# Moving two more embedding tables from gather to one-hot matmul selection, and clearing the gather pause and landing lists

A Trainium2 kernel in raw Bass, reviewed for correctness before it was run.

## The reference

~~~python
import numpy as np
import jax
import jax.numpy as jnp
def _softmax(x, axis=-1):
    return jax.nn.softmax(x, axis=axis)
def _gelu(x):
    return jax.nn.gelu(x, approximate=True)
def _silu(x):
    return jax.nn.silu(x)
def _sigmoid(x):
    return jax.nn.sigmoid(x)
def _layernorm(x, axis=-1, eps=1e-05):
    m = jnp.mean(x, axis=axis, keepdims=True)
    v = jnp.var(x, axis=axis, keepdims=True)
    return (x - m) / jnp.sqrt(v + eps)
def _scatter_add(tgt, idx, src, axis=0):
    return tgt.at[idx].add(src)
def _segment_sum(src, seg, n):
    return jax.ops.segment_sum(src, seg, n)
kernel_name = 'mk_dlrm_tower_d1_rec_r8_55998f'
def setup_inputs(seed: int=0):
    np.random.seed(seed)
    _w = jnp.asarray
    def _rec_inputs():
        import jax
        import jax.numpy as jnp
        _tk = jax.random.key(seed)
        ids = jnp.stack([jax.random.randint(jax.random.fold_in(_tk, 200 + f), (512,), 0, v, jnp.int32) for f, v in enumerate([125000, 1250, 1000, 12500, 1000, 12500, 1250, 1000, 1250, 1000, 1000, 12500, 1000, 1000, 12500, 1000, 1250, 12500, 1250, 12500, 1250, 1000, 1000, 1000, 1250, 1000])], axis=1)
        tbl_0 = 0.05 * jax.random.normal(jax.random.fold_in(_tk, 500 + 0), (125000, 128), jnp.float32)
        tbl_1 = 0.05 * jax.random.normal(jax.random.fold_in(_tk, 500 + 1), (1250, 128), jnp.float32)
        tbl_2 = 0.05 * jax.random.normal(jax.random.fold_in(_tk, 500 + 2), (1000, 128), jnp.float32)
        tbl_3 = 0.05 * jax.random.normal(jax.random.fold_in(_tk, 500 + 3), (12500, 128), jnp.float32)
        tbl_4 = 0.05 * jax.random.normal(jax.random.fold_in(_tk, 500 + 4), (1000, 128), jnp.float32)
        tbl_5 = 0.05 * jax.random.normal(jax.random.fold_in(_tk, 500 + 5), (12500, 128), jnp.float32)
        tbl_6 = 0.05 * jax.random.normal(jax.random.fold_in(_tk, 500 + 6), (1250, 128), jnp.float32)
        tbl_7 = 0.05 * jax.random.normal(jax.random.fold_in(_tk, 500 + 7), (1000, 128), jnp.float32)
        tbl_8 = 0.05 * jax.random.normal(jax.random.fold_in(_tk, 500 + 8), (1250, 128), jnp.float32)
        tbl_9 = 0.05 * jax.random.normal(jax.random.fold_in(_tk, 500 + 9), (1000, 128), jnp.float32)
        tbl_10 = 0.05 * jax.random.normal(jax.random.fold_in(_tk, 500 + 10), (1000, 128), jnp.float32)
        tbl_11 = 0.05 * jax.random.normal(jax.random.fold_in(_tk, 500 + 11), (12500, 128), jnp.float32)
        tbl_12 = 0.05 * jax.random.normal(jax.random.fold_in(_tk, 500 + 12), (1000, 128), jnp.float32)
        tbl_13 = 0.05 * jax.random.normal(jax.random.fold_in(_tk, 500 + 13), (1000, 128), jnp.float32)
        tbl_14 = 0.05 * jax.random.normal(jax.random.fold_in(_tk, 500 + 14), (12500, 128), jnp.float32)
        tbl_15 = 0.05 * jax.random.normal(jax.random.fold_in(_tk, 500 + 15), (1000, 128), jnp.float32)
        tbl_16 = 0.05 * jax.random.normal(jax.random.fold_in(_tk, 500 + 16), (1250, 128), jnp.float32)
        tbl_17 = 0.05 * jax.random.normal(jax.random.fold_in(_tk, 500 + 17), (12500, 128), jnp.float32)
        tbl_18 = 0.05 * jax.random.normal(jax.random.fold_in(_tk, 500 + 18), (1250, 128), jnp.float32)
        tbl_19 = 0.05 * jax.random.normal(jax.random.fold_in(_tk, 500 + 19), (12500, 128), jnp.float32)
        tbl_20 = 0.05 * jax.random.normal(jax.random.fold_in(_tk, 500 + 20), (1250, 128), jnp.float32)
        tbl_21 = 0.05 * jax.random.normal(jax.random.fold_in(_tk, 500 + 21), (1000, 128), jnp.float32)
        tbl_22 = 0.05 * jax.random.normal(jax.random.fold_in(_tk, 500 + 22), (1000, 128), jnp.float32)
        tbl_23 = 0.05 * jax.random.normal(jax.random.fold_in(_tk, 500 + 23), (1000, 128), jnp.float32)
        tbl_24 = 0.05 * jax.random.normal(jax.random.fold_in(_tk, 500 + 24), (1250, 128), jnp.float32)
        tbl_25 = 0.05 * jax.random.normal(jax.random.fold_in(_tk, 500 + 25), (1000, 128), jnp.float32)
        _rk = jax.random.fold_in(_tk, 7)
        r_dense_features = -0.000520686 + 1.00062 * jax.random.normal(jax.random.fold_in(_rk, 101), (512, 128), jnp.float32)
        W_top1 = 0.0405887 * jax.random.normal(jax.random.fold_in(_tk, 801), (607, 512), jnp.float32)
        W_top2 = 0.0441942 * jax.random.normal(jax.random.fold_in(_tk, 802), (512, 256), jnp.float32)
        W_top3 = 0.0625 * jax.random.normal(jax.random.fold_in(_tk, 803), (256, 1), jnp.float32)
        b_top1 = jnp.zeros((512,), jnp.float32)
        b_top2 = jnp.zeros((256,), jnp.float32)
        return (r_dense_features, ids, tbl_0, tbl_1, tbl_2, tbl_3, tbl_4, tbl_5, tbl_6, tbl_7, tbl_8, tbl_9, tbl_10, tbl_11, tbl_12, tbl_13, tbl_14, tbl_15, tbl_16, tbl_17, tbl_18, tbl_19, tbl_20, tbl_21, tbl_22, tbl_23, tbl_24, tbl_25, W_top1, b_top1, W_top2, b_top2, W_top3)
    r_dense_features, ids, tbl_0, tbl_1, tbl_2, tbl_3, tbl_4, tbl_5, tbl_6, tbl_7, tbl_8, tbl_9, tbl_10, tbl_11, tbl_12, tbl_13, tbl_14, tbl_15, tbl_16, tbl_17, tbl_18, tbl_19, tbl_20, tbl_21, tbl_22, tbl_23, tbl_24, tbl_25, W_top1, b_top1, W_top2, b_top2, W_top3 = _rec_inputs()
    def _L0_rec_setup():
        import jax, jax.numpy as jnp
        import numpy as np
        F = 26
        N = F + 1
        _TRIU_I, _TRIU_J = np.triu_indices(N, k=1)
        key = jax.random.key(seed)
        k1, k2 = jax.random.split(key)
        B, D = (2048, 128)
        dense_features = jax.random.normal(k1, (B, D), dtype=jnp.float32)
        sparse_features = jax.random.normal(k2, (B, F, D), dtype=jnp.float32)
        return {'dense_features': dense_features, 'sparse_features': sparse_features}
    _L0_rec_all = _L0_rec_setup()
    _L0_rec_in = {k: v for k, v in _L0_rec_all.items() if k in ()}
    del _L0_rec_all
    return {'r_dense_features': r_dense_features, 'ids': ids, 'tbl_0': tbl_0, 'tbl_1': tbl_1, 'tbl_2': tbl_2, 'tbl_3': tbl_3, 'tbl_4': tbl_4, 'tbl_5': tbl_5, 'tbl_6': tbl_6, 'tbl_7': tbl_7, 'tbl_8': tbl_8, 'tbl_9': tbl_9, 'tbl_10': tbl_10, 'tbl_11': tbl_11, 'tbl_12': tbl_12, 'tbl_13': tbl_13, 'tbl_14': tbl_14, 'tbl_15': tbl_15, 'tbl_16': tbl_16, 'tbl_17': tbl_17, 'tbl_18': tbl_18, 'tbl_19': tbl_19, 'tbl_20': tbl_20, 'tbl_21': tbl_21, 'tbl_22': tbl_22, 'tbl_23': tbl_23, 'tbl_24': tbl_24, 'tbl_25': tbl_25, 'W_top1': W_top1, 'b_top1': b_top1, 'W_top2': W_top2, 'b_top2': b_top2, 'W_top3': W_top3}
def reference(r_dense_features, ids, tbl_0, tbl_1, tbl_2, tbl_3, tbl_4, tbl_5, tbl_6, tbl_7, tbl_8, tbl_9, tbl_10, tbl_11, tbl_12, tbl_13, tbl_14, tbl_15, tbl_16, tbl_17, tbl_18, tbl_19, tbl_20, tbl_21, tbl_22, tbl_23, tbl_24, tbl_25, W_top1, b_top1, W_top2, b_top2, W_top3):
    import jax
    import jax.numpy as jnp
    def _L0_rec_ref(dense_features, sparse_features):
        import jax, jax.numpy as jnp
        import numpy as np
        F = 26
        N = F + 1
        _TRIU_I, _TRIU_J = np.triu_indices(N, k=1)
        combined = jnp.concatenate([dense_features[:, None, :], sparse_features], axis=1)
        interactions = jnp.einsum('bnd,bmd->bnm', combined, combined)
        interactions_flat = interactions[:, _TRIU_I, _TRIU_J]
        return jnp.concatenate([dense_features, interactions_flat], axis=1)
    e = jnp.stack([tbl_0[ids[:, 0]], tbl_1[ids[:, 1]], tbl_2[ids[:, 2]], tbl_3[ids[:, 3]], tbl_4[ids[:, 4]], tbl_5[ids[:, 5]], tbl_6[ids[:, 6]], tbl_7[ids[:, 7]], tbl_8[ids[:, 8]], tbl_9[ids[:, 9]], tbl_10[ids[:, 10]], tbl_11[ids[:, 11]], tbl_12[ids[:, 12]], tbl_13[ids[:, 13]], tbl_14[ids[:, 14]], tbl_15[ids[:, 15]], tbl_16[ids[:, 16]], tbl_17[ids[:, 17]], tbl_18[ids[:, 18]], tbl_19[ids[:, 19]], tbl_20[ids[:, 20]], tbl_21[ids[:, 21]], tbl_22[ids[:, 22]], tbl_23[ids[:, 23]], tbl_24[ids[:, 24]], tbl_25[ids[:, 25]]], axis=1)
    z = _L0_rec_ref(r_dense_features, e)
    z = z.reshape(z.shape[0], -1)
    h = jnp.concatenate([z, r_dense_features], axis=1)
    h = jnp.maximum(h @ W_top1 + b_top1, 0.0)
    h = jnp.maximum(h @ W_top2 + b_top2, 0.0)
    y = h @ W_top3
    return y
_drawn_inputs = setup_inputs
def setup_inputs(seed=0):
    import zlib
    import numpy as np
    out = dict(_drawn_inputs(seed))
    spreads = {'b_top1': (0.0, 0.1), 'b_top2': (0.0, 0.1)}
    factors = {}
    for name, (base, spread) in spreads.items():
        noise = np.random.default_rng([zlib.crc32(name.encode()), seed]).standard_normal(out[name].shape)
        drawn = base * np.exp(spread * noise) if base else spread * noise
        out[name] = jnp.asarray(drawn.astype(out[name].dtype))
    for name, factor in factors.items():
        out[name] = (out[name] * factor).astype(out[name].dtype)
    return out
~~~

## The kernel before

This version passed the check below.

~~~python
from contextlib import ExitStack
import concourse.bass as bass
import numpy as np
from concourse import mybir
F32 = mybir.dt.float32
F32R = mybir.dt.float32r
I32 = mybir.dt.int32
U32 = mybir.dt.uint32
ALU = mybir.AluOpType
ACT = mybir.ActivationFunctionType
P = 128
BATCH = 512
TILES = BATCH // P
DIM = 128
NUM_TABLES = 26
NODES = NUM_TABLES + 1
SLOTS = 32
QUAD = 32
TABLE_ROWS = [125000, 1250, 1000, 12500, 1000, 12500, 1250, 1000, 1250, 1000, 1000, 12500, 1000,
              1000, 12500, 1000, 1250, 12500, 1250, 12500, 1250, 1000, 1000, 1000, 1250, 1000]
FULL_CHUNKS = 8
ACT_CHUNK = FULL_CHUNKS - 1
LONG_CHUNKS = 2
NUM_PICKED = 14
PAIRS = NUM_PICKED // 2
SHORT_ROWS = P * FULL_CHUNKS
BY_ROWS = sorted((f for f, rows in enumerate(TABLE_ROWS) if rows <= P * (FULL_CHUNKS + LONG_CHUNKS)),
                 key=lambda f: TABLE_ROWS[f])[:NUM_PICKED]
LONG = [f for f in BY_ROWS if TABLE_ROWS[f] > SHORT_ROWS]
PICKED = LONG + [f for f in BY_ROWS if f not in LONG]
PASSES = []
for pair in range(PAIRS):
    if 2 * pair < len(LONG):
        PASSES.append((pair, SHORT_ROWS, LONG_CHUNKS, True, False))
        PASSES.append((pair, 0, FULL_CHUNKS, False, True))
    else:
        PASSES.append((pair, 0, FULL_CHUNKS, True, True))
NP = len(PASSES)
CHUNKS_OF = [n for _, _, n, _, _ in PASSES]
DVE_CHUNKS = [min(n, ACT_CHUNK) for n in CHUNKS_OF]
ACT_CHUNKS = [n - d for n, d in zip(CHUNKS_OF, DVE_CHUNKS)]
CHUNKS_BEFORE = [sum(CHUNKS_OF[:p]) for p in range(NP + 1)]
DVE_BEFORE = [sum(DVE_CHUNKS[:p]) for p in range(NP + 1)]
ACT_BEFORE = [sum(ACT_CHUNKS[:p]) for p in range(NP + 1)]
LAST_PASS = [max(p for p in range(NP) if PASSES[p][0] == pair) for pair in range(PAIRS)]
FIRST_PASS = [min(p for p in range(NP) if PASSES[p][0] == pair) for pair in range(PAIRS)]
GATHERED = [f for f in range(NUM_TABLES) if f not in PICKED]
NODE_AT = [0] + [1 + f for f in PICKED + GATHERED]
FIRST_GATHERED = 1 + NUM_PICKED
IDS_RING = 2
PASS_RING = 3
TABLE_RING = 2 * PASS_RING
GROUPS = [range(s, min(s + 4, len(GATHERED))) for s in range(0, len(GATHERED), 4)]
NG = len(GROUPS)
GATHER_RING = 3
PICK_TURNS = {NP - 3: [(0, 0)], NP - 2: [(0, 1)], NP - 1: [(0, 2), (1, 0)]}
DENSE_PASS = 2
PAUSES = {(3, 1): 1, (3, 2): 2}
LANDED = {0: [(2, 2), (3, 0)], 2: [(3, 1)]}
LO_AFTER = [[0], [1, 2]] + [[p + 1] for p in range(2, NP - 1)] + [[]]
def raw_slot(p):
    return 2 * ((p - NP) % PASS_RING)
def last_use(p, c):
    for q in range(p - 1, -1, -1):
        if c < CHUNKS_OF[q]:
            return CHUNKS_BEFORE[q] + c + 1
    return None
IN_COLUMNS = np.arange(P).reshape(2, 2, QUAD).transpose(0, 2, 1).reshape(P)
REPEATS = [0, 1, 9]
SLOT_NODE = list(range(NODES)) + REPEATS
LAYERS = [[(30, 23), (30, 19), (30, 5), (28, 1)],
          [(8, 2), (10, 7), (15, 11), (19, 15)]]
CHUNKS = 4
BIAS_QUAD, BIAS_ROW = 3, P - 1
H1, H2 = 512, 256
K1, K2 = H1 // P, H2 // P
H1_ACT = 3
PARTS = [(0, QUAD // 2), (QUAD // 2, QUAD)]
def pair_rows():
    held = {}
    for quads in LAYERS:
        for q, (rows, c0) in enumerate(quads):
            for k in range(CHUNKS):
                for r in range(rows):
                    held[QUAD * q + r, k] = (SLOT_NODE[r], c0 + k)
    at = {}
    for place, (i, c) in held.items():
        if i != c:
            at[min(i, c), max(i, c)] = place
    assert len(at) == NODES * (NODES - 1) // 2
    out = []
    for (i, c), (part, chunk) in at.items():
        a, b = sorted((NODE_AT[i], NODE_AT[c]))
        out.append((part, chunk, DIM + a * NODES - a * (a + 1) // 2 + (b - a - 1)))
    return out
def mover(t, g):
    return ["scalar", "scalar", "vector"][g] if t == 0 else ["scalar", "vector"][g % 2]
def moved_count(engine, tile, group):
    return sum(mover(t, g) == engine for t in range(tile + 1) for g in range(NG)
               if (t, g) <= (tile, group))
def pieces_of(t):
    return PARTS if t == 0 else [(0, QUAD)]
def pieces_before(t):
    return sum(len(pieces_of(u)) for u in range(t))
def build(nc, dense, ids, ids_picked, picked_tables, tables, w1, w2, last_weights, out):
    with ExitStack() as ctx:
        def sb(name, shape, dt=F32):
            return ctx.enter_context(nc.sbuf_tensor(name, shape, dt))
        def psum(name, shape):
            return ctx.enter_context(nc.psum_tensor(name, shape, F32))
        def sem(name):
            return ctx.enter_context(nc.semaphore(name))
        ids_sb = sb("ids_sb", [P, TILES, NUM_TABLES], I32)
        ids_row = sb("ids_row", [P, IDS_RING, 2, BATCH], I32)
        dense_sb = sb("dense_sb", [P, TILES, DIM])
        w2_sb = sb("w2_sb", [P, K1, H2])
        last_sb = sb("last_sb", [P, 2, K2])
        w3_sb, b2_sb = last_sb[:, 0], last_sb[:, 1]
        identity = sb("identity", [P, P])
        row_number = {0: sb("row_number", [P, FULL_CHUNKS]), SHORT_ROWS: sb("row_number_long", [P, LONG_CHUNKS])}
        minus_row = sb("minus_row", [P, FULL_CHUNKS])
        distance = sb("distance", [P, 2, BATCH])
        table_raw = sb("table_raw", [P, TABLE_RING, FULL_CHUNKS, DIM])
        table_hi = sb("table_hi", [P, 2, 2, FULL_CHUNKS, DIM], F32R)
        table_lo = sb("table_lo", [P, 2, 2, FULL_CHUNKS, DIM], F32R)
        onehot = sb("onehot", [P, FULL_CHUNKS, 2, BATCH], F32R)
        w1_slots = table_raw[:, 0:3].rearrange("p s c d -> p (s c d)")
        w1_sb = w1_slots.rearrange("p (c o) -> p c o", o=H1)
        rows = sb("rows", [P, GATHER_RING, len(GATHERED), DIM])
        dense_t = sb("dense_t", [DIM, BATCH])
        cols = sb("cols", [DIM, BATCH, SLOTS])
        z = sb("z", [P, 2, CHUNKS, P])
        h1 = sb("h1", [P, 2, K1, P])
        h2 = sb("h2", [P, 2, K2, P])
        y_sb = sb("y_sb", [1, BATCH])
        dots_ps = psum("dots_ps", [P, QUAD, 2, SLOTS])
        acc_ps = [psum("acc_ps0", [P, 512]), psum("acc_ps1", [P, 512])]
        turn_ps = [psum("turn_ps0", [P, 4, P]), psum("turn_ps1", [P, 4, P])]
        spare = [dots_ps[:, 8 * i:8 * (i + 1)].rearrange("p b e c -> p (b e c)") for i in range(2)]
        def picked_ps(pair):
            return [acc_ps[0][:], acc_ps[1][:]] if (PAIRS - 1 - pair) % 2 == 0 else spare
        def h1_ps(o):
            return acc_ps[0][:, o * P:(o + 1) * P] if o < H1_ACT else acc_ps[1][:, 0:P]
        def h2_ps(t, o):
            if t >= TILES - 2:
                return turn_ps[o][:, 0, :]
            return acc_ps[0][:, 3 * P:4 * P] if o == 0 else acc_ps[1][:, P:2 * P]
        def y_ps(t):
            return turn_ps[1][0:1, 1, :] if t >= TILES - 2 else acc_ps[1][0:1, 2 * P:3 * P]
        ids_in = sem("ids_in")
        ids_row_in = [sem(f"ids_row_in{i}") for i in range(IDS_RING)]
        dense_in = sem("dense_in")
        w1_in = sem("w1_in")
        w2_in = sem("w2_in")
        small_in = sem("small_in")
        table_in = [sem(f"table_in{i}") for i in range(TABLE_RING)]
        rows_in = [[sem(f"rows_in{t}_{g}") for g in range(NG)] for t in range(TILES)]
        ones_ready = sem("ones_ready")
        identity_ready = sem("identity_ready")
        numbers_ready = sem("numbers_ready")
        cleared = sem("cleared")
        hi_ready = sem("hi_ready")
        lo_ready = sem("lo_ready")
        onehot_ready = {"scalar": sem("onehot_ready_act"), "vector": sem("onehot_ready_dve")}
        distance_ready = sem("distance_ready")
        hi_used = sem("hi_used")
        chunk_done = sem("chunk_done")
        last_done = sem("last_done")
        picked_moved = sem("picked_moved")
        first_moved = sem("first_moved")
        rest_moved = sem("rest_moved")
        dense_turned = sem("dense_turned")
        dense_moved = sem("dense_moved")
        turned = sem("turned")
        turned_moved = {"scalar": sem("turned_moved_act"), "vector": sem("turned_moved_dve")}
        dots_done = sem("dots_done")
        under_moved = {"scalar": sem("under_moved_act"), "vector": sem("under_moved_dve")}
        z_ready = {"scalar": sem("z_ready_act"), "vector": sem("z_ready_dve")}
        w1_folded = sem("w1_folded")
        layer1_done = sem("layer1_done")
        h1_ready = {"scalar": sem("h1_ready_act"), "vector": sem("h1_ready_dve")}
        layer2_done = sem("layer2_done")
        h2_ready = {"scalar": sem("h2_ready_act"), "vector": sem("h2_ready_dve")}
        layer3_done = sem("layer3_done")
        y_moved = sem("y_moved")
        out_done = sem("out_done")
        block = ctx.enter_context(nc.Block())
        @block.sync
        def _(sp):
            def load_ids_row(pair):
                src = ids_picked[pair:pair + 1].to_broadcast([P, 2, BATCH])
                sp.dma_start(ids_row[:, pair % IDS_RING], src).then_inc(ids_row_in[pair % IDS_RING], 16)
            def load_tables(p):
                n = CHUNKS_OF[p]
                for i in range(2):
                    slot = raw_slot(p) + i
                    r0 = 2 * P * CHUNKS_BEFORE[p] + i * P * n
                    src = picked_tables[r0:r0 + P * n].rearrange("(p c) d -> p c d", c=n)
                    sp.dma_start(table_raw[:, slot, 0:n], src).then_inc(table_in[slot], 16)
            load_ids_row(0)
            load_tables(0)
            load_tables(1)
            load_ids_row(1)
            load_tables(2)
            sp.dma_start(dense_sb[:], dense).then_inc(dense_in, 16)
            sp.dma_start(w2_sb[:], w2).then_inc(w2_in, 16)
            sp.dma_start(last_sb[:], last_weights).then_inc(small_in, 16)
            for pair in range(IDS_RING, PAIRS):
                p = FIRST_PASS[pair]
                if p >= PASS_RING:
                    sp.wait_ge(lo_ready, p - PASS_RING + 1)
                    load_tables(p)
                last = LAST_PASS[pair - IDS_RING]
                sp.wait_ge(onehot_ready["vector"], DVE_BEFORE[last + 1])
                sp.wait_ge(onehot_ready["scalar"], ACT_BEFORE[last + 1])
                load_ids_row(pair)
            sp.wait_ge(lo_ready, NP - 1)
            sp.dma_start(w1_sb, w1).then_inc(w1_in, 16)
            sp.wait_ge(y_moved, TILES)
            sp.dma_start(out.rearrange("(o b) c -> o (b c)", o=1), y_sb[:]).then_inc(out_done, 16)
            sp.wait_ge(out_done, 16)
        @block.gpsimd
        def _(pool):
            nc.gpsimd.iota(row_number[0][:], pattern=[[1, FULL_CHUNKS]], base=0, channel_multiplier=FULL_CHUNKS,
                           allow_small_or_imprecise_dtypes=True).then_inc(numbers_ready, 1)
            nc.gpsimd.iota(row_number[SHORT_ROWS][:], pattern=[[1, LONG_CHUNKS]], base=SHORT_ROWS,
                           channel_multiplier=LONG_CHUNKS,
                           allow_small_or_imprecise_dtypes=True).then_inc(numbers_ready, 1)
            nc.gpsimd.iota(minus_row[:], pattern=[[-1, FULL_CHUNKS]], base=0, channel_multiplier=-FULL_CHUNKS,
                           allow_small_or_imprecise_dtypes=True).then_inc(numbers_ready, 1)
            nc.gpsimd.memset(identity[:], 1.0).then_inc(ones_ready, 1)
            pool.wait_ge(ones_ready, 1)
            nc.gpsimd.affine_select(out=identity[:], in_=identity[:], compare_op=ALU.is_equal, fill=0.0,
                                    base=0, pattern=[[-1, P]],
                                    channel_multiplier=1).then_inc(identity_ready, 1)
            pool.wait_ge(ids_in, 16)
            for t in range(TILES):
                for g, group in enumerate(GROUPS):
                    if t >= GATHER_RING:
                        pool.wait_ge(turned, (t - GATHER_RING) * NG + g + 1)
                    if (t, g) in PAUSES:
                        pool.wait_ge(dots_done, 2 * (PAUSES[t, g] + 1))
                    for n in group:
                        f = GATHERED[n]
                        index = bass.IndirectOffsetOnAxis(ap=ids_sb[:, t, f:f + 1].bitcast(U32), axis=0)
                        nc.gpsimd.indirect_dma_start(rows[:, t % GATHER_RING, n, :], None, tables[f][:, :],
                                                     index).then_inc(rows_in[t][g], 16)
        def move_turned(engine, wait_ge, copy, t, g):
            if t >= TILES or mover(t, g) != engine:
                return
            wait_ge(turned, t * NG + g + 1)
            n0, n1 = FIRST_GATHERED + GROUPS[g][0], FIRST_GATHERED + GROUPS[g][-1] + 1
            bank = turn_ps[(1 + t * NG + g) % 2]
            copy(cols[:, t * P:(t + 1) * P, n0:n1].rearrange("d b n -> d n b"),
                 bank[:, 0:n1 - n0, :]).then_inc(turned_moved[engine], 1)
        def move_columns(copy, t, s, samples, layer):
            b0, b1 = samples
            for q, (rows_of, c0) in enumerate(LAYERS[layer]):
                src = dots_ps[QUAD * s:QUAD * s + rows_of, b0:b1, s % 2, c0 - 1:c0 - 1 + CHUNKS]
                last = copy(z[QUAD * q:QUAD * q + rows_of, t % 2, :, QUAD * s + b0:QUAD * s + b1],
                            src.rearrange("i b c -> i c b"))
            return last
        def move_under(engine, wait_ge, copy, t, i, s):
            wait_ge(dots_done, 2 * t + (i + 1 if len(pieces_of(t)) == 2 else 2))
            if t >= 2:
                wait_ge(layer1_done, 2 * (t - 1))
            if t == 0:
                wait_ge(cleared, 2)
            move_columns(copy, t, s, pieces_of(t)[i], 0).then_inc(under_moved[engine], 1)
        def move_over(engine, wait_ge, copy, t, i, s):
            wait_ge(under_moved[engine], 2 * (pieces_before(t) + i) + s // 2 + 1)
            move_columns(copy, t, s, pieces_of(t)[i], 1).then_inc(z_ready[engine], 1)
        @block.scalar
        def _(act):
            act.dma_start(ids_sb[:], ids).then_inc(ids_in, 16)
            def copy(dst, src):
                return nc.scalar.activation(dst, src, ACT.Copy)
            def split_hi(p):
                n = CHUNKS_OF[p]
                if p >= 2:
                    act.wait_ge(hi_used, p - 1)
                    act.wait_ge(lo_ready, p - 1)
                for i in range(2):
                    slot = raw_slot(p) + i
                    act.wait_ge(table_in[slot], 16 * (p // PASS_RING + 1))
                    copy(table_hi[:, p % 2, i, 0:n], table_raw[:, slot, 0:n]).then_inc(hi_ready, 1)
            def measure(p):
                pair = PASSES[p][0]
                act.wait_ge(ids_row_in[pair % IDS_RING], 16 * (pair // IDS_RING + 1))
                if ACT_BEFORE[p] == 0:
                    act.wait_ge(numbers_ready, 3)
                else:
                    act.wait_ge(onehot_ready["scalar"], ACT_BEFORE[p])
                nc.scalar.activation(distance[:], ids_row[:, pair % IDS_RING], ACT.Abs,
                                     bias=minus_row[:, ACT_CHUNK:ACT_CHUNK + 1]).then_inc(distance_ready, 1)
            def finish_onehot(p):
                used = last_use(p, ACT_CHUNK)
                if used:
                    act.wait_ge(chunk_done, used)
                act.wait_ge(distance_ready, ACT_BEFORE[p + 1])
                nc.scalar.activation(onehot[:, ACT_CHUNK], distance[:], ACT.Relu, bias=1.0,
                                     scale=-1.0).then_inc(onehot_ready["scalar"], 1)
            def move_picked(pair):
                act.wait_ge(chunk_done, CHUNKS_BEFORE[LAST_PASS[pair] + 1])
                for i in range(2):
                    place = 1 + 2 * pair + i
                    src = picked_ps(pair)[i]
                    if place in REPEATS:
                        copy(cols[:, :, NODES + REPEATS.index(place)], src)
                    copy(cols[:, :, place], src).then_inc(picked_moved, 1)
            def move_group(t, g):
                move_turned("scalar", act.wait_ge, copy, t, g)
            def move_dense(part):
                turned_ps = turn_ps[0][:].rearrange("d t b -> d (t b)")
                if part == 0:
                    act.wait_ge(dense_turned, 1)
                    copy(dense_t[:].rearrange("d (h e j) -> d h e j", e=2, j=QUAD),
                         turned_ps.rearrange("d (h j e) -> d h e j", e=2, j=QUAD)).then_inc(dense_moved, 1)
                else:
                    slot = 0 if part == 1 else NODES + REPEATS.index(0)
                    copy(cols[:, :, slot], turned_ps).then_inc(dense_moved, 1)
            split_hi(0)
            measure(1)
            finish_onehot(1)
            split_hi(1)
            for p in range(1, NP):
                if p >= 2:
                    measure(p)
                if p + 1 < NP:
                    split_hi(p + 1)
                if p >= 2:
                    finish_onehot(p)
                for t, g in PICK_TURNS.get(p - 1, ()):
                    move_group(t, g)
                if PASSES[p - 1][4]:
                    move_picked(PASSES[p - 1][0])
                if p - DENSE_PASS in (1, 2, 3):
                    move_dense(p - DENSE_PASS - 1)
            for t, g in PICK_TURNS.get(NP - 1, ()):
                move_group(t, g)
            act.wait_ge(last_done, 1)
            copy(cols[:, 0:P, NUM_PICKED - 1], picked_ps(PAIRS - 1)[0][:, 0:P]).then_inc(first_moved, 1)
            copy(cols[:, P:BATCH, NUM_PICKED - 1], picked_ps(PAIRS - 1)[0][:, P:BATCH]).then_inc(rest_moved, 1)
            for g in range(NG):
                if (1, g) not in PICK_TURNS[NP - 1]:
                    move_group(1, g)
            act.wait_ge(small_in, 16)
            def evacuate(t, i, s):
                move_under("scalar", act.wait_ge, copy, t, i, s)
                move_over("scalar", act.wait_ge, copy, t, i, s)
            def activate1(t):
                act.wait_ge(layer1_done, 2 * t + 1)
                if t >= 2:
                    act.wait_ge(layer2_done, 2 * (t - 1))
                nc.scalar.activation(h1[:, t % 2, 0:H1_ACT, :].rearrange("p k b -> p (k b)"),
                                     acc_ps[0][:, 0:H1_ACT * P], ACT.Relu).then_inc(h1_ready["scalar"], 1)
            def activate2(t):
                act.wait_ge(layer2_done, 2 * t + 1)
                if t >= 2:
                    act.wait_ge(layer3_done, t - 1)
                nc.scalar.activation(h2[:, t % 2, 0, :], h2_ps(t, 0), ACT.Relu,
                                     bias=b2_sb[:, 0:1]).then_inc(h2_ready["scalar"], 1)
            for i in range(2):
                evacuate(0, i, 0)
                evacuate(0, i, 2)
            for t in range(TILES):
                move_group(t + 2, 0)
                if t + 1 < TILES:
                    evacuate(t + 1, 0, 0)
                activate1(t)
                if t == 0:
                    for g in range(2, NG):
                        move_group(t + 2, g)
                if t + 1 < TILES:
                    evacuate(t + 1, 0, 2)
                activate2(t)
                if t >= 1:
                    for g in range(2, NG):
                        move_group(t + 2, g)
        @block.vector
        def _(dve):
            copy = nc.vector.tensor_copy
            nc.vector.memset(z[0:QUAD * BIAS_QUAD], 0.0)
            nc.vector.memset(z[QUAD * BIAS_QUAD:P], 1.0).then_inc(cleared, 1)
            nc.vector.memset(cols[:, :, len(SLOT_NODE):SLOTS], 0.0).then_inc(cleared, 1)
            def make_onehot(p):
                pair, first_row = PASSES[p][0:2]
                dve.wait_ge(ids_row_in[pair % IDS_RING], 16 * (pair // IDS_RING + 1))
                for c in range(DVE_CHUNKS[p]):
                    used = last_use(p, c)
                    if used:
                        dve.wait_ge(chunk_done, used)
                    nc.vector.tensor_scalar(onehot[:, c], ids_row[:, pair % IDS_RING],
                                            row_number[first_row][:, c:c + 1], None,
                                            ALU.is_equal).then_inc(onehot_ready["vector"], 1)
            def split_lo(p):
                n = CHUNKS_OF[p]
                slot = raw_slot(p)
                dve.wait_ge(hi_ready, 2 * p + 2)
                if p >= 2:
                    dve.wait_ge(chunk_done, CHUNKS_BEFORE[p - 1])
                nc.vector.tensor_tensor(table_lo[:, p % 2, :, 0:n], table_raw[:, slot:slot + 2, 0:n],
                                        table_hi[:, p % 2, :, 0:n], ALU.subtract).then_inc(lo_ready, 1)
            def move_group(t, g):
                move_turned("vector", dve.wait_ge, copy, t, g)
            dve.wait_ge(numbers_ready, 3)
            for p in range(NP):
                make_onehot(p)
                for q in LO_AFTER[p]:
                    split_lo(q)
                for t, g in PICK_TURNS.get(p, ()):
                    move_group(t, g)
            dve.wait_ge(w1_in, 16)
            nc.vector.tensor_tensor(w1_sb[:, CHUNKS], w1_sb[:, CHUNKS], w1_sb[:, CHUNKS + 1],
                                    ALU.add).then_inc(w1_folded, 1)
            dve.wait_ge(last_done, 2)
            copy(cols[:, 0:P, NUM_PICKED], picked_ps(PAIRS - 1)[1][:, 0:P]).then_inc(first_moved, 1)
            for g in range(NG):
                if (1, g) not in PICK_TURNS[NP - 1]:
                    move_group(1, g)
            copy(cols[:, P:BATCH, NUM_PICKED], picked_ps(PAIRS - 1)[1][:, P:BATCH]).then_inc(rest_moved, 1)
            dve.wait_ge(small_in, 16)
            def under(t, i, s):
                move_under("vector", dve.wait_ge, copy, t, i, s)
            def over(t, i, s):
                move_over("vector", dve.wait_ge, copy, t, i, s)
            def activate1(t):
                dve.wait_ge(layer1_done, 2 * t + 2)
                if t >= 2:
                    dve.wait_ge(layer2_done, 2 * (t - 1))
                nc.vector.tensor_scalar(h1[:, t % 2, H1_ACT, :], h1_ps(H1_ACT), 0.0, None,
                                        ALU.max).then_inc(h1_ready["vector"], 1)
            def activate2(t):
                dve.wait_ge(layer2_done, 2 * t + 2)
                if t >= 2:
                    dve.wait_ge(layer3_done, t - 1)
                nc.vector.tensor_scalar(h2[:, t % 2, 1, :], h2_ps(t, 1), b2_sb[:, 1:2], 0.0,
                                        ALU.add, ALU.max).then_inc(h2_ready["vector"], 1)
            def move_y(t):
                dve.wait_ge(layer3_done, t + 1)
                copy(y_sb[:, t * P:(t + 1) * P], y_ps(t)).then_inc(y_moved, 1)
            for i in range(2):
                for s in (1, 3):
                    under(0, i, s)
                    over(0, i, s)
            for t in range(TILES):
                if t >= 1:
                    move_y(t - 1)
                move_group(t + 2, 1)
                if t + 1 < TILES:
                    under(t + 1, 0, 1)
                    over(t + 1, 0, 1)
                if t + 1 < TILES:
                    under(t + 1, 0, 3)
                activate1(t)
                if t + 1 < TILES:
                    over(t + 1, 0, 3)
                activate2(t)
            move_y(TILES - 1)
        @block.tensor
        def _(pe):
            def pick(p):
                pair, _, n, first, last_one = PASSES[p]
                sums = picked_ps(pair)
                pe.wait_ge(hi_ready, 2 * p + 2)
                if first and pair >= 2:
                    pe.wait_ge(picked_moved, 2 * (pair - 1))
                for c in range(n):
                    if c == ACT_CHUNK:
                        pe.wait_ge(onehot_ready["scalar"], ACT_BEFORE[p + 1])
                    else:
                        pe.wait_ge(onehot_ready["vector"], DVE_BEFORE[p] + c + 1)
                    for i in range(2):
                        last = nc.tensor.matmul(sums[i], table_hi[:, p % 2, i, c, :], onehot[:, c, i, :],
                                                start=first and c == 0, stop=False)
                last.then_inc(hi_used, 1)
                if p == DENSE_PASS:
                    turn_dense()
                for t, g in PICK_TURNS.get(p, ()):
                    turn(t, g)
                pe.wait_ge(lo_ready, p + 1)
                def low(i, c):
                    return nc.tensor.matmul(sums[i], table_lo[:, p % 2, i, c, :],
                                            onehot[:, c, i, :], start=False, stop=last_one and c == n - 1)
                if p < NP - 1:
                    for c in range(n):
                        low(0, c)
                        low(1, c).then_inc(chunk_done, 1)
                else:
                    for i in range(2):
                        for c in range(n):
                            last = low(i, c)
                        last.then_inc(last_done, 1)
            def turn_dense():
                pe.wait_ge(dense_in, 16)
                for t in range(TILES):
                    last = nc.tensor.transpose(turn_ps[0][:, t, :], dense_sb[:, t, :], identity[:])
                last.then_inc(dense_turned, 1)
            def turn(t, g):
                if t >= TILES:
                    return
                m = t * NG + g
                pe.wait_ge(rows_in[t][g], 16 * len(GROUPS[g]))
                if m == 1:
                    pe.wait_ge(dense_moved, 3)
                if m >= 2:
                    before = ((m - 2) // NG, (m - 2) % NG)
                    engine = mover(*before)
                    pe.wait_ge(turned_moved[engine], moved_count(engine, *before))
                for i, n in enumerate(GROUPS[g]):
                    last = nc.tensor.transpose(turn_ps[(1 + m) % 2][:, i, :], rows[:, t % GATHER_RING, n, :],
                                               identity[:])
                last.then_inc(turned, 1)
            def dots(t, between=None):
                if t == 0:
                    pe.wait_ge(dense_moved, 3)
                    pe.wait_ge(picked_moved, NUM_PICKED - 2)
                    pe.wait_ge(first_moved, 2)
                    pe.wait_ge(cleared, 2)
                for u, g in LANDED.get(t, ()):
                    pe.wait_ge(rows_in[u][g], 16 * len(GROUPS[g]))
                if t == 1:
                    pe.wait_ge(rest_moved, 2)
                for engine in ("scalar", "vector"):
                    pe.wait_ge(turned_moved[engine], moved_count(engine, t, NG - 1))
                for i, (b0, b1) in enumerate(PARTS):
                    for engine in ("scalar", "vector"):
                        if t == 1:
                            pe.wait_ge(z_ready[engine], 2 * (i + 1))
                        if t >= 2:
                            pe.wait_ge(z_ready[engine], 2 * pieces_before(t))
                    for b in range(b0, b1):
                        for g in range(2):
                            first = t * P + 2 * QUAD * g + 2 * b
                            two = cols[:, first:first + 2, :]
                            last = nc.tensor.matmul(dots_ps[2 * QUAD * g:2 * QUAD * (g + 1), b, :, 0:NODES - 1],
                                                    two.rearrange("d b n -> d (b n)"), two[:, :, 1:NODES],
                                                    start=True, stop=True)
                    last.then_inc(dots_done, 1)
                    if i == 0 and between:
                        between()
            def layer1_dense(t):
                if t == 0:
                    pe.wait_ge(w1_folded, 1)
                    pe.wait_ge(rest_moved, 2)
                for o in range(K1):
                    if t >= 1 and o == 0:
                        pe.wait_ge(h1_ready["scalar"], t)
                        pe.wait_ge(h2_ready["scalar"], min(t, TILES - 2))
                    if t >= 1 and o == H1_ACT:
                        pe.wait_ge(h1_ready["vector"], t)
                        pe.wait_ge(y_moved, min(t, TILES - 2))
                    nc.tensor.matmul(h1_ps(o), w1_sb[:, CHUNKS, o * P:(o + 1) * P],
                                     dense_t[:, t * P:(t + 1) * P], start=o in (0, H1_ACT), stop=False,
                                     skip_group_check=True)
            def layer1(t, blocks):
                pe.wait_ge(z_ready["scalar"], 2 * pieces_before(t + 1))
                pe.wait_ge(z_ready["vector"], 2 * pieces_before(t + 1))
                for o in blocks:
                    for c in range(CHUNKS):
                        last = nc.tensor.matmul(h1_ps(o), w1_sb[:, c, o * P:(o + 1) * P], z[:, t % 2, c, :],
                                                start=False, stop=(c == CHUNKS - 1), skip_group_check=True)
                last.then_inc(layer1_done, 1)
            def layer2(t):
                if t == 0:
                    pe.wait_ge(w2_in, 16)
                if t >= 1:
                    pe.wait_ge(y_moved, t)
                pe.wait_ge(h1_ready["scalar"], t + 1)
                for o in range(K2):
                    for k in range(K1):
                        if o == 0 and k == H1_ACT:
                            pe.wait_ge(h1_ready["vector"], t + 1)
                        last = nc.tensor.matmul(h2_ps(t, o), w2_sb[:, k, o * P:(o + 1) * P],
                                                h1[:, t % 2, k, :], start=(k == 0), stop=(k == K1 - 1))
                    last.then_inc(layer2_done, 1)
            def layer3(t):
                if t == 0:
                    pe.wait_ge(small_in, 16)
                pe.wait_ge(h2_ready["scalar"], t + 1)
                pe.wait_ge(h2_ready["vector"], t + 1)
                for k in range(K2):
                    last = nc.tensor.matmul(y_ps(t), w3_sb[:, k:k + 1], h2[:, t % 2, k, :],
                                            start=(k == 0), stop=(k == K2 - 1))
                last.then_inc(layer3_done, 1)
            pe.wait_ge(identity_ready, 1)
            for p in range(NP):
                pick(p)
            for g in range(NG):
                if (1, g) not in PICK_TURNS[NP - 1]:
                    turn(1, g)
            dots(0)
            layer1_dense(0)
            dots(1)
            turn(2, 0)
            turn(2, 1)
            layer1(0, range(H1_ACT))
            for g in range(2, NG):
                turn(2, g)
            layer1(0, (H1_ACT,))
            layer2(0)
            for t in range(1, TILES):
                if t + 1 < TILES:
                    dots(t + 1, between=lambda: layer3(t - 1))
                    turn(t + 2, 0)
                    turn(t + 2, 1)
                layer1_dense(t)
                if t + 1 == TILES:
                    layer3(t - 1)
                layer1(t, range(H1_ACT))
                layer1(t, (H1_ACT,))
                layer2(t)
                for g in range(2, NG):
                    turn(t + 2, g)
            layer3(TILES - 1)
def kernel(**inputs):
    import concourse.bacc as bacc
    from concourse.bass_utils import run_bass_kernel_spmd
    nc = bacc.Bacc("TRN2", target_bir_lowering=False, num_devices=1)
    arrays = {}
    def declare(name, a):
        a = np.ascontiguousarray(a)
        arrays[name] = a
        return nc.dram_tensor(name, a.shape, mybir.dt.from_np(a.dtype), kind="ExternalInput").ap()
    w = np.asarray(inputs["W_top1"])
    w1 = np.zeros((P, CHUNKS + 2, H1), w.dtype)
    part, chunk, row = np.array(pair_rows()).T
    w1[part, chunk] = w[row]
    w1[BIAS_ROW, 0] = inputs["b_top1"]
    w1[:, CHUNKS] = w[:DIM]
    w1[:, CHUNKS + 1] = w[-DIM:]
    order = (np.arange(TILES)[:, None] * P + IN_COLUMNS).reshape(BATCH)
    ids = np.asarray(inputs["ids"])[order]
    padded = np.zeros((2 * P * CHUNKS_BEFORE[NP], DIM), w.dtype)
    for p, (pair, first_row, n, _, _) in enumerate(PASSES):
        for i in range(2):
            part = np.asarray(inputs[f"tbl_{PICKED[2 * pair + i]}"])[first_row:first_row + P * n]
            r0 = 2 * P * CHUNKS_BEFORE[p] + i * P * n
            padded[r0:r0 + len(part)] = part
    out = nc.dram_tensor("out_y", (BATCH, 1), F32, kind="ExternalOutput").ap()
    build(nc,
          declare("dense", np.asarray(inputs["r_dense_features"])[order].reshape(TILES, P, DIM).transpose(1, 0, 2)),
          declare("ids", ids.reshape(TILES, P, NUM_TABLES).transpose(1, 0, 2)),
          declare("ids_picked", ids[:, PICKED].T.reshape(PAIRS, 2, BATCH)),
          declare("picked_tables", padded),
          {f: declare(f"tbl_{f}", inputs[f"tbl_{f}"]) for f in GATHERED},
          declare("w1", w1),
          declare("w2", np.asarray(inputs["W_top2"]).reshape(K1, P, H2).transpose(1, 0, 2)),
          declare("last_weights", np.stack([np.asarray(inputs["W_top3"]).reshape(K2, P).T,
                                            np.asarray(inputs["b_top2"]).reshape(K2, P).T], axis=1)),
          out)
    result = run_bass_kernel_spmd(nc, [arrays], core_ids=[0])
    return result.results[0]["out_y"]
~~~

## The change

The change raises `NUM_PICKED` from 14 to 16, so that sixteen small tables are looked up on the TensorEngine by one-hot matmuls and only ten are fetched by indirect DMA. The two added tables have 1250 rows, so a second pair is now split into a short pass over its last rows and a full pass. All pass, chunk and group lists are derived from the constant. With fewer gathers to spread out, the hand-placed `PAUSES` and `LANDED` entries are emptied.

~~~diff
--- before.py
+++ after.py
@@ -20,9 +20,9 @@
               1000, 12500, 1000, 1250, 12500, 1250, 12500, 1250, 1000, 1000, 1000, 1250, 1000]
 FULL_CHUNKS = 8
 ACT_CHUNK = FULL_CHUNKS - 1
 LONG_CHUNKS = 2
-NUM_PICKED = 14
+NUM_PICKED = 16
 PAIRS = NUM_PICKED // 2
 SHORT_ROWS = P * FULL_CHUNKS
 BY_ROWS = sorted((f for f, rows in enumerate(TABLE_ROWS) if rows <= P * (FULL_CHUNKS + LONG_CHUNKS)),
                  key=lambda f: TABLE_ROWS[f])[:NUM_PICKED]
@@ -54,10 +54,10 @@
 NG = len(GROUPS)
 GATHER_RING = 3
 PICK_TURNS = {NP - 3: [(0, 0)], NP - 2: [(0, 1)], NP - 1: [(0, 2), (1, 0)]}
 DENSE_PASS = 2
-PAUSES = {(3, 1): 1, (3, 2): 2}
-LANDED = {0: [(2, 2), (3, 0)], 2: [(3, 1)]}
+PAUSES = {}
+LANDED = {}
 LO_AFTER = [[0], [1, 2]] + [[p + 1] for p in range(2, NP - 1)] + [[]]
 def raw_slot(p):
     return 2 * ((p - NP) % PASS_RING)
 def last_use(p, c):
~~~

## The check

The check is the build for the chip, then a run in the instruction-level simulator with its race detector on. The run must end, and the outputs must be finite and agree with the reference within bounds. The ways it can end:

A. it passes
B. a data race: two accesses to the same memory (SBUF, PSUM or DRAM) that nothing orders, a PSUM bank conflict among them
C. a semaphore race: a wait that different increments can meet, or an increment or clear that is not ordered with a wait and can change what the wait sees
D. deadlock or hang: instructions wait on each other for ever, whether the build finds the cycle, the simulator stops, or the run times out
E. NaN or inf turns up in an output or on the way
F. wrong values: finite, but they differ from the reference by more than the check allows
G. a read of memory that was never written or still holds another tile's data, or an access out of bounds
H. the build refuses the kernel: no space, an operand or instruction that the hardware rules do not allow, or a check of the builder such as low-precision accumulation
I. the chip stops the program with an error

## The review, before the run

**Derived lists.** Twelve tables have 1000 rows and seven have 1250, so sixteen picked tables give `LONG = [1, 6, 8, 16]`. Pairs 0 and 1 are both long. `PAIRS` = 8, `NP` = 10, `CHUNKS_OF` = [2,8,2,8,8,8,8,8,8,8], `FIRST_PASS` = [0,2,4,5,6,7,8,9], `LAST_PASS` = [1,3,4,5,6,7,8,9]. Before, only pair 0 was long, with `NP` = 8 and `FIRST_PASS` = [0,2,3,4,5,6,7].

**Table loads (least trust).** `sync` issues `load_tables(0)`, `(1)` and `(2)` up front. The loop `for pair in range(IDS_RING, PAIRS)` then loads only `p = FIRST_PASS[pair]`.
- Before, that covered passes 3 to 7, so every pass was loaded.
- Now it covers passes 4 to 9. Pass 3 is the second pass of pair 1, so it is no pair's first pass, and no line loads it.

**Consequence in semaphore values.** `raw_slot(3)` = 2·((3−10)%3) = 4. `split_hi(3)` waits `table_in[4]` for 16·(3//3+1) = 32.
- Pass 0 also sits in slot 4 and gives 16.
- The next load into slot 4 is pass 6, which sits behind `sp.wait_ge(lo_ready, p - PASS_RING + 1)` = 4, meaning after `split_lo(3)`.
- `split_lo(3)` waits `hi_ready` ≥ 8, which only `split_hi(3)` can supply. The cycle is closed.

**Each engine at that point.**
- ACT finishes `split_hi(2)` and `measure(2)`, then stops in `split_hi(3)`. `hi_used` ≥ 2 and `lo_ready` ≥ 2 are met, but `table_in[4]` stays at 16.
- DVE finishes `make_onehot(2)`, with its count at 11, and stops in `split_lo(3)` because `hi_ready` stays at 6.
- PE finishes `pick(2)` with `turn_dense`, then stops in `pick(3)` on `hi_ready` ≥ 8.
- SP loads passes 4 and 5. It then waits for `onehot_ready["vector"]` ≥ `DVE_BEFORE[4]` = 18, which stands at 11.
- Pool issues the gathers of tiles 0 to 2, then waits for `turned` ≥ 1, which never comes.

No engine can move.

**A second fault behind the first.** The ACT loop calls `measure(p)` and `finish_onehot(p)` for every p ≥ 2, but pass 2 now has two chunks and `ACT_CHUNKS[2]` = 0.
- `finish_onehot(2)` would wait `distance_ready` ≥ `ACT_BEFORE[3]` = 1, which `measure(1)` already met. It would read `distance` with nothing ordering it after `measure(2)`.
- It would also raise `onehot_ready["scalar"]` to 2, the value `pick(3)` waits for, so every later wait would be one early.
- In program order `split_hi(3)` stands between `measure(2)` and `finish_onehot(2)`, so the run never reaches this race.

**Races before the stall.**
- `load_tables(4)` reuses slots 0 and 1 after `lo_ready` ≥ 2. `load_tables(5)` reuses slots 2 and 3 after `lo_ready` ≥ 3. Both are safe.
- `load_ids_row(2)` waits for vector 9 and scalar 1, after all of pair 0's readers. Safe.
- `measure(2)` overwrites `distance` after `onehot_ready["scalar"]` ≥ 1, so `finish_onehot(1)` has read it. Safe.
- `split_hi(2)` waits `hi_used` ≥ 1 and `lo_ready` ≥ 1, and `split_lo(2)` waits `chunk_done` ≥ 2. The parity reuse of `table_hi` and `table_lo` is safe.
- `make_onehot(2)` waits `chunk_done` 3 and 4 for chunks 0 and 1. Safe.
- Pair 0 now sums in `spare` and pair 1 in `acc_ps`. These are different banks and each group has its own start.

**Build, space and shapes.**
- `rows` shrinks to ten tables and no other SBUF tensor grows.
- `LO_AFTER` has ten entries.
- The last group has two tables, and its waits use `len(GROUPS[g])`.
- `REPEATS` place 9 is still a picked place (pair 4, i = 0).
- `w1_slots` covers raw slots 0 to 2, the slots of passes 7 and 8.

**Emptied lists.** `PAUSES` and `LANDED` only add waits. `rows` reuse is still held by `turned`, and reads by `rows_in`. None of this is reached for tile 3.

Chances: A 2%, B 3%, C 1%, D 91%, E 0.5%, F 1%, G 0.5%, H 1%, I 0%.

Forecast: D.

## The result

The version deadlocked.

~~~text
DeadlockException: Deadlock detected!
simulate(): machine quiescent with 7 timeline(s) still parked — deadlock:
  core 0 I-205: parked on SemWait { wait: SyncWait { sync_type: semaphore, id: 142, ant_name: Some("turned"), wait_mode: sem_ge_imm, wait_value: Some(1), wait_reg: None }, receive_overhead_ns: 8 }
  core 0 I-264: parked on SemWait { wait: SyncWait { sync_type: semaphore, id: 111, ant_name: Some("table_in4"), wait_mode: sem_ge_imm, wait_value: Some(32), wait_reg: None }, receive_overhead_ns: 8 }
  core 0 I-266: parked on DeviceAcquire { device: Engine { engine: Activation, component: WAIT_STAGE }, role: OTHER, parts: DeviceParts { mask: 65535, mode: 0 } }
  core 0 I-268: parked on DeviceAcquire { device: Engine { engine: Activation, component: WAIT_STAGE }, role: OTHER, parts: DeviceParts { mask: 65535, mode: 0 } }
  core 0 I-555: parked on SemWait { wait: SyncWait { sync_type: semaphore, id: 129, ant_name: Some("hi_ready"), wait_mode: sem_ge_imm, wait_value: Some(8), wait_reg: None }, receive_overhead_ns: 11 }
  core 0 I-73: parked on SemWait { wait: SyncWait { sync_type: semaphore, id: 132, ant_name: Some("onehot_ready_dve"), wait_mode: sem_ge_imm, wait_value: Some(18), wait_reg: None }, receive_overhead_ns: 0 }
  core 0 I-905: parked on SemWait { wait: SyncWait { sync_type: semaphore, id: 129, ant_name: Some("hi_ready"), wait_mode: sem_ge_imm, wait_value: Some(8), wait_reg: None }, receive_overhead_ns: 12 }
  Core 0: ACT waits for SP, SP waits for DVE, DVE waits for ACT.
  Core 0: ACT is stuck at I-264 (Activation, kernel.py:277): table_in4 (Sem111) is 16 and must be >= 32. SP I-76 (DMACopy, kernel.py:199) would add 16, but comes 2 instructions after I-73, where SP is stuck; 1 more instruction would add to it.
  Core 0: SP is stuck at I-73 (EventSemaphore, just before kernel.py:192): onehot_ready_dve (Sem132) is 11 and must be >= 18. DVE I-559 (TensorScalarPtr, kernel.py:393) would add 1, but comes 3 instructions after I-555, where DVE is stuck; 48 more instructions would add to it.
  Core 0: DVE is stuck at I-555 (EventSemaphore, just before kernel.py:402): hi_ready (Sem129) is 6 and must be >= 8. ACT I-264 (Activation, kernel.py:277) would add 1, but ACT is stuck at it; 13 more instructions would add to it.
  Core 0: PL is stuck at I-205 (RegisterMove, just before kernel.py:246): turned (Sem142) is 0 and must be >= 1. PE I-1105 (Matmult, kernel.py:511) would add 1, but comes 152 instructions after I-905, where PE is stuck; 11 more instructions would add to it.
[cut]
~~~

## The repair

A later version passed the same check. Against the failing version:

~~~diff
--- before.py
+++ after.py
@@ -21,7 +21,7 @@
 FULL_CHUNKS = 8
 ACT_CHUNK = FULL_CHUNKS - 1
 LONG_CHUNKS = 2
-NUM_PICKED = 16
+NUM_PICKED = 14
 PAIRS = NUM_PICKED // 2
 SHORT_ROWS = P * FULL_CHUNKS
 BY_ROWS = sorted((f for f, rows in enumerate(TABLE_ROWS) if rows <= P * (FULL_CHUNKS + LONG_CHUNKS)),
@@ -57,6 +57,7 @@
 DENSE_PASS = 2
 PAUSES = {}
 LANDED = {}
+BREATH = 256
 LO_AFTER = [[0], [1, 2]] + [[p + 1] for p in range(2, NP - 1)] + [[]]
 def raw_slot(p):
     return 2 * ((p - NP) % PASS_RING)
@@ -126,6 +127,7 @@
         onehot = sb("onehot", [P, FULL_CHUNKS, 2, BATCH], F32R)
         w1_slots = table_raw[:, 0:3].rearrange("p s c d -> p (s c d)")
         w1_sb = w1_slots.rearrange("p (c o) -> p c o", o=H1)
+        breath = sb("breath", [P, BREATH])
         rows = sb("rows", [P, GATHER_RING, len(GATHERED), DIM])
         dense_t = sb("dense_t", [DIM, BATCH])
         cols = sb("cols", [DIM, BATCH, SLOTS])
@@ -148,6 +150,7 @@
         def y_ps(t):
             return turn_ps[1][0:1, 1, :] if t >= TILES - 2 else acc_ps[1][0:1, 2 * P:3 * P]
         ids_in = sem("ids_in")
+        breathed = sem("breathed")
         ids_row_in = [sem(f"ids_row_in{i}") for i in range(IDS_RING)]
         dense_in = sem("dense_in")
         w1_in = sem("w1_in")
@@ -242,9 +245,13 @@
                         pool.wait_ge(dots_done, 2 * (PAUSES[t, g] + 1))
                     for n in group:
                         f = GATHERED[n]
+                        k = t * len(GATHERED) + n
                         index = bass.IndirectOffsetOnAxis(ap=ids_sb[:, t, f:f + 1].bitcast(U32), axis=0)
                         nc.gpsimd.indirect_dma_start(rows[:, t % GATHER_RING, n, :], None, tables[f][:, :],
                                                      index).then_inc(rows_in[t][g], 16)
+                        if k:
+                            pool.wait_ge(breathed, k)
+                        nc.gpsimd.memset(breath[:], 0.0).then_inc(breathed, 1)
         def move_turned(engine, wait_ge, copy, t, g):
             if t >= TILES or mover(t, g) != engine:
                 return
~~~

## Which parts matter

Each of these was run through the same check:

- only the part of the repair at lines 24 to 24 (from `NUM_PICKED = 16`) of the failing version: passed the check
- only the part of the repair at lines 60 to 60 (from `LO_AFTER = [[0], [1, 2]] + [[p + 1] for p in range(2, NP - 1)] + [[]]`) of the failing version: deadlocked, as before
- only the part of the repair at lines 151 to 151 (from `ids_row_in = [sem(f"ids_row_in{i}") for i in range(IDS_RING)]`) of the failing version: deadlocked, as before
- only the part of the repair at lines 245 to 245 (from `index = bass.IndirectOffsetOnAxis(ap=ids_sb[:, t, f:f + 1].bitcast(U32`) of the failing version: deadlocked, as before

## Why

**The fault.** `NUM_PICKED = 16` picks four 1250-row tables, so `LONG` = [1, 6, 8, 16], and pairs 0 and 1 each take two passes. `NP` becomes 10, `FIRST_PASS` = [0,2,4,5,6,7,8,9] and `LAST_PASS` = [1,3,4,5,6,7,8,9].

The sync engine still loads tables as if only pair 0 were long. It issues `load_tables(0)`, `load_tables(1)` and `load_tables(2)` up front. The loop `for pair in range(IDS_RING, PAIRS):` then takes `p = FIRST_PASS[pair]`, which gives passes 4 to 9. Pass 3 is the second pass of pair 1, and no line loads it. At 14 the loop gave passes 3 to 7 and nothing was missing.

**How the message comes about.** `raw_slot(3)` = 2·((3−10)%3) = 4. Passes 0, 3, 6 and 9 share slot 4 and wait for 16, 32, 48 and 64, but only three loads signal it. The message agrees: `table_in4` is 16, and only SP I-76 and "1 more instruction" would add to it. Those are passes 6 and 9.

In code order:
- ACT, loop trip p = 2: `measure(2)`, then `split_hi(3)`, which waits for `table_in4` ≥ 32.
- SP, trip pair = 3: loads pass 5, then waits for `onehot_ready["vector"]` ≥ `DVE_BEFORE[4]` = 18. The next signal on slot 4, pass 6's load, comes later, in trip pair = 4.
- DVE, trip p = 2: `make_onehot(2)` brings the count to 2+7+2 = 11. `split_lo(3)` then waits for `hi_ready` ≥ 8. The twelfth one-hot comes after it, in `make_onehot(3)`.

So ACT waits for SP, SP for DVE, and DVE for ACT, whose three finished splits left `hi_ready` at 6. PE stops in `pick(3)` on the same value. Pool has issued the gathers of tiles 0 to 2 and waits for `turned` ≥ 1. These two are blocked, but they are not in the cycle.

SP I-76 is not the missing instruction. Moving it earlier would not help: it brings pass 6's rows, and its own wait, `lo_ready` ≥ 4, needs `split_lo(3)`.

**The repair.** `NUM_PICKED = 14` alone passed the check. It leaves one long pair, so every pass after the first three is again some pair's first pass, and each is loaded. This removes the deadlock rather than hiding it, but it does so by withdrawing the change to `NUM_PICKED`. The sync loop still assumes that only pair 0 has two passes.

The `breath` lines have nothing to do with the fault. The parts at lines 60, 151 and 245, each alone, deadlocked as before. The `breath` buffer and the `memset` with its wait were not shown alone, but line 24 passes without them. `PAUSES = {}` and `LANDED = {}` stay empty in the repair and in the line 24 run, which both passed, so they are innocent too.

**What is not settled.** To keep 16, pass 3 must be loaded after `lo_ready` ≥ 1 (not run). That is probably not enough.
- `measure(2)` and `finish_onehot(2)` run although `ACT_CHUNKS[2]` is 0.
- `finish_onehot(2)` would raise `onehot_ready["scalar"]` to 2, the value `pick(3)` takes as its own.
- `finish_onehot(3)` would then write `onehot[:, ACT_CHUNK]` with no wait that holds it back from `pick(3)`'s reads.

With 16, the failing run got through `measure(2)` but stopped in `split_hi(3)`, ahead of `finish_onehot(2)`, so no printed run shows this.

## On a chip

Yes, it would hang on a chip too: the program contains no DMA for pass 3, and the next load that would raise `table_in4` to 32, pass 6's, waits for `split_lo(3)`, which itself needs `split_hi(3)`; so `table_in4` cannot reach 32, whatever the timing. This rests on the code; the Trainium skill's page "Debugging Trainium Hangs" lists unsatisfiable semaphore waits among the causes of a hang, and such a run ends at the execution timeout.

## The review in hindsight

The review was right, in the letter and in the cause. The deciding step was to write out `FIRST_PASS` for the new constant and hold it against the sync loop: "Pass 3 is the second pass of pair 1, so it is no pair's first pass, and no line loads it."

It then followed slot 4 to the required value 32, with only pass 0's 16 present, and closed the cycle through `lo_ready` and `hi_ready`. Its stopping values match the tool's: `table_in4` at 16, `hi_ready` at 6 against 8, the vector one-hot count at 11 against 18, and `turned` waited for at 1.

It named the cycle through pass 6's own `lo_ready` ≥ 4. The tool's cycle goes through the one-hot wait that SP meets first, which the review also listed under SP. Both hold.

It kept the second fault, `finish_onehot(2)` on a pass with no ACT chunk, apart. It placed that after `split_hi(3)` in program order, and so did not let it pull the forecast towards a race. No run shows that second fault.

## What to carry to other kernels

When a constant changes how many work items split into several passes, write out the derived lists and check that the loop which issues the loads visits every pass, not only the first pass of each item. For each ring slot, count the loads that signal it against the waits on it; here slot 4 had four waits and three loads. In a deadlock message, the instruction that "would add" may belong to a later use of the slot, so ask whether the one that should have come first exists at all.
